# A change to a kernel

A Trainium2 kernel in raw Bass. Each change is traced through the code before it is run; then its result is given, and at the end why.

## The inputs

The reference program's inputs, by name, type and shape:

~~~text
x: float32 [1, 256, 512]
ctx_512: float32 [1, 4096, 128]
L0_xattn_Wq: float32 [2048, 512]
L0_xattn_w_kc_q: float32 [16, 128, 384]
L0_xattn_w_kc_kv: float32 [16, 128, 128]
L0_xattn_W_qr: float32 [16, 384, 64]
L0_xattn_W_kr: float32 [16, 128, 64]
L0_xattn_Wo: float32 [512, 2048]
L0_attn_ln_w: float32 [512]
L0_attn_ln_b: float32 [512]
L0_attn_W_in: float32 [512, 1536]
L0_attn_W_out: float32 [512, 512]
L0_ffn_w1: float32 [1408, 512]
L0_ffn_w2: float32 [512, 1408]
L0_ffn_w3: float32 [1408, 512]
~~~

## The kernel

This version passes the check below. Parts that the changes do not touch are left out, as marked.

~~~python
import concourse.bass as bass
from concourse import mybir
from contextlib import ExitStack
TOK = 256
TT = TOK // 128
DM = 512
DK = DM // 128
KEYS = 4096
DC = 128
XH = 16
HK = 128
DCQ = 384
QC = DCQ // 128
RR = 64
AH = 16
DH = DM // AH
ROT = DH // 2
HPG = 128 // DH
FG = DM // 128
FF = 1408
# ... lines 21 to 23 left out
def program(nc, x_in, ctxT, kcos, ksin, qcos, qsin, wq, wkcq, wqr, wkr, wkv, wo,
            ln_w, ln_b, w_q, w_k, w_v, w_out, acos, asin, w1, w2, w3, out):
    f32, f32r, bf16, f16 = mybir.dt.float32, mybir.dt.float32r, mybir.dt.bfloat16, mybir.dt.float16
    ALU, ACT, AX = mybir.AluOpType, mybir.ActivationFunctionType, mybir.AxisListType
    KB = 1024
    EXLAG, LOLAG, AVLAG, CXLAG = 8, 16, 24, 32
    TURN, LAST = 48, 6
    KSCALE, QSCALE, PSCALE = 2.0 ** 15, 2.0 ** 15, 2.0 ** 15
    TINY = 1e-30
    NCH = KEYS // 512
    SPLIT_STEPS = (12, 14, 16, 17, 18, 19, 20, 21, 22, 23)
    PRODUCT_STEPS = (18, 19, 20, 21, 22, 23)
    EARLY = NCH
    STEPS = XH + 6
    QKV_BANK = ((4, 2, 3), (5, 6, 3))
    HPARTS = ((0, 6 * 128), (6 * 128, FF))
    ASCALE = float(DH) ** -0.5
    WPIECES = 8
    UNITS = AH // 2
    ctx = ExitStack()
    with ctx:
        A = 16512
        B = A + 64 * KB
        C = B + 32 * KB
        D = C + 32 * KB
        EF = D + 32 * KB
        G = EF + 28 * KB
        def at(name, offset, shape, dt=f32):
            return nc.alloc_sbuf_tensor_at(name, shape, dt, offset=offset)
        WQG = 4
        wkcq_sb = at("wkcq_sb", A, [128, 2, WQG, DCQ])
# ... lines 55 to 70 stand in the diff
        KH = at("KH", B + 16 * KB, [128, KEYS], f16)
        KL = at("KL", B + 24 * KB, [128, KEYS], f16)
        split = at("split", C, [128, 4, 16, 2, 128], f16)
        QF = at("QF", D, [128, XH, TOK])
        pT16 = at("pT16", EF, [128, 4, 8, 2, 128], f16)
        wkv_sb = at("wkv_sb", EF + 16 * KB, [128, XH, HK])
# ... lines 77 to 80 left out
        wo_sb = [at(f"wo_sb{k}", o, [128, XH // 2, DM]) for k, o in enumerate((B, D + 16 * KB))]
# ... lines 82 to 88 left out
        z1 = at("z1", A + 58 * KB, [128, TT, DM])
        kT = at("kT", D + 16 * KB, [128, FG, TOK])
        v_sb = at("v_sb", C + 16 * KB, [128, TT, DM])
        qT = at("qT", EF + 16 * KB, [128, TT, FG, 128])
# ... lines 93 to 98 stand in the diff
        w1b = at("w1b", EF, [128, DK * FF], bf16)
        w3b = at("w3b", A + 32 * KB, [128, DK * FF], bf16)
        w2b = at("w2b", A + 43 * KB, [128, FC * DM], bf16)
        h2 = at("h2", C, [128, TT, DM])
# ... lines 103 to 109 left out
        def small(name, shape, dt=f32):
            size = 4 if dt == f32 or dt == f32r else 2
            for n in shape[1:]:
                size *= n
            t = at(name, off[0], shape, dt)
            off[0] += (size + 31) // 32 * 32
            return t
# ... lines 117 to 120 left out
        qcur = at("qcur", shared, [128, 3, 2, TOK], f16)
        qscaled = at("qscaled", shared + 3 * KB, [128, TOK])
        ident = small("ident", [128, 128])
        ones = small("ones", [128, 128])
# ... lines 125 to 127 left out
        cT = small("cT", [128, FG, TOK])
        junk = small("junk", [128, FF], bf16)
        qcos_sb = at("qcos_sb", tables, [128, QC * TOK])
# ... lines 131 to 141 left out
        negm = small("negm", [128, 3])
# ... lines 143 to 151 stand in the diff
        qpart, qtotal, qunscale, qrec, qfac = [at(name, EF + 24 * KB + 64 * k, [128, XH]) for k, name in enumerate(
            ("qpart", "qtotal", "qunscale", "qrec", "qfac"))]
# ... lines 154 to 161 stand in the diff
        wscale = small("wscale", [128, 3])
# ... lines 163 to 171 left out
        ps = ctx.enter_context(nc.psum_tensor("ps", [128, 8 * 512], f32))
        def bank(n, a=0, b=512):
            return ps[:, n * 512 + a:n * 512 + b]
        def sem(name):
            return ctx.enter_context(nc.semaphore(name))
        aav_done = sem("aav_done")
        aexp_done = sem("aexp_done")
# ... lines 179 to 184 left out
        cT_done = sem("cT_done")
# ... lines 186 to 193 left out
        dve_chain = sem("dve_chain")
# ... lines 195 to 211 left out
        kh_done = sem("kh_done")
        kl_done = sem("kl_done")
        kmul_done = sem("kmul_done")
        kr_done = sem("kr_done")
# ... lines 216 to 222 stand in the diff
        qtotal_done = sem("qtotal_done")
        qtotal_ps = sem("qtotal_ps")
# ... lines 225 to 234 stand in the diff
        qf_done = sem("qf_done")
        qhk_copied = sem("qhk_copied")
        qhk_done = sem("qhk_done")
# ... lines 238 to 240 left out
        qr_copied = sem("qr_copied")
        qr_done = sem("qr_done")
        qrope_done = sem("qrope_done")
# ... lines 244 to 253 left out
        v_copied = sem("v_copied")
# ... lines 255 to 261 left out
        wkv_in = sem("wkv_in")
# ... lines 263 to 269 stand in the diff
        wo_lo_done = sem("wo_lo_done")
# ... lines 271 to 284 left out
        ctx_in = [sem(f"ctx_in{k}") for k in range(2)]
        wo_in = [sem(f"wo_in{k}") for k in range(4)]
# ... lines 287 to 289 left out
        wqr_in = [sem(f"wqr_in{k}") for k in range(2)]
        wq_in = [sem(f"wq_in{k}") for k in range(XH // WQG)]
        def wait(eng, sem, value):
            if not isinstance(value, int) or value > 0:
                eng.wait_ge(sem, value)
# ... lines 295 to 311 left out
        def wq_pair(w, q):
            first = 2 * q % WQG * HK
            return w[:, 2 * q // WQG % 2, :, first:first + 2 * HK]
        def score_bank(s):
            r, c = s // 8, s % 8 // 2
# ... lines 317 to 322 stand in the diff
            return w[h // (XH // 2)][:, h % (XH // 2), :]
        block = ctx.enter_context(nc.Block())
        @block.sync
        def _(sp):
            def load_wq(g):
                if g >= 2:
                    sp.wait_ge(qhk_done, 2 * (g - 1))
# ... lines 330 to 334 left out
            def load_ctx(n):
                if n >= 2:
# ... lines 337 to 368 stand in the diff
            load_wq(3)
            load_ctx(3)
            load_wkcq(3)
            for n in range(4, NCH):
                load_ctx(n)
            sp.wait_ge(qr_done, XH)
            sp.wait_ge(kl_done, NCH)
            for k in range(4):
                key = slice(k * 1024, (k + 1) * 1024)
# ... lines 378 to 388 stand in the diff
            sp.dma_start(acs[:, :, 1], asin).then_inc(lnp_in, 16)
            def turn_row(r):
                for c in range(4):
# ... lines 392 to 394 left out
                    part = split[:, split_slot(r, c // 2), c % 2 * 8:c % 2 * 8 + 8]
                    sp.dma_start_transpose(pT16[:, c].rearrange("p b x q -> p (b x) q"),
# ... lines 397 to 402 stand in the diff
            sp.dma_start(winv_sb[:, :, :], w_v).then_inc(win_in, 16)
# ... lines 404 to 413 left out
        def _(pool):
# ... lines 415 to 417 left out
            for m in (ident, identb):
                nc.gpsimd.affine_select(out=m[:, :], in_=m[:, :], compare_op=ALU.not_equal, fill=1.0, base=0,
# ... lines 420 to 431 stand in the diff
                    query_sum(p - 2)
# ... lines 433 to 441 stand in the diff
                if p != 3:
                    query_sum(p - 2)
            def head_queries(h):
                k = (h + 2) % 3
                pool.wait_ge(qfac_done, 1 if h < 2 else 2)
                wait(pool, scores_done, 8 * (h - 2))
                nc.gpsimd.tensor_scalar(qscaled[:, :], QF[:, h, :], qfac[:, h:h + 1], None, ALU.mult).then_inc(qscaled_done, 1)
# ... lines 449 to 495 left out
        def _(pe):
# ... lines 497 to 500 left out
            def token_transposes(src, first, count):
# ... lines 502 to 505 left out
                last.then_inc(count, 1)
# ... lines 507 to 510 left out
            pe.wait_ge(const_done, 4)
# ... lines 512 to 518 stand in the diff
                for a in range(2):
                    last = nc.tensor.matmul(bank(n % 2, a * TOK, (a + 1) * TOK), wkv_sb[:, 2 * n + a, :],
                                            ctx_c[:, 2 * n + a, :], start=True, stop=True)
                last.then_inc(ctxl_ps, 1)
# ... lines 523 to 532 left out
            def attention_step(i, s):
                if active(i, s, 0):
# ... lines 535 to 560 left out
                    if j % 2 == 1:
                        last.then_inc(scores_done, 1)
                if active(i, s, AVLAG):
                    row, r = row_of(i, s, AVLAG)
                    b = (s - AVLAG) % 8
# ... lines 566 to 572 stand in the diff
                        pe.wait_ge(pt_in[b // 2], 16 * row + 16)
# ... lines 574 to 579 left out
                    last.then_inc(av_done, 1)
# ... lines 581 to 584 left out
            def query_total(k):
# ... lines 586 to 592 stand in the diff
            token_transposes(z0, 0, zT_done)
            for p in range(STEPS):
                if p % 2 == 0 and p < XH:
                    q = p // 2
                    wait(pe, qhk_copied, q)
# ... lines 598 to 612 left out
                if 0 <= h < XH:
# ... lines 614 to 616 left out
                    wait(pe, qrot_done, 5 * (h - 1))
                    for c in range(QC):
                        o = (2 + h % 2 * 2) * 512 + c * TOK
# ... lines 620 to 658 stand in the diff
                    if t == 0 and h == XH // 2:
# ... lines 660 to 663 left out
            def weight_sum(j, dst):
                pe.wait_ge(wtot_done, j + 1)
                nc.tensor.matmul(dst, ones[:, :], wtot[:, j:j + 1], start=True, stop=True).then_inc(wsum_done, 1)
# ... lines 667 to 697 left out
            def head_scores(v):
# ... lines 699 to 703 left out
                if v == 1:
                    pe.wait_ge(wmean_done, 1)
                wait(pe, aexp_done, 4 * (v - 1))
                for t in range(TT):
                    for x in range(2):
                        part = slice((first + x) * DH, (first + x + 1) * DH)
                        last = nc.tensor.matmul(bank(4 + v % 2 * 2 + x, t * TOK, (t + 1) * TOK), qT[part, t, g, :],
# ... lines 711 to 718 stand in the diff
                            o = (k * TT + t) * 128
                            last = nc.tensor.transpose(bank(x, o, o + 128), prob[:, v % 4, x, t, k * 128:(k + 1) * 128],
                                                       ident[:, :])
# ... lines 722 to 741 stand in the diff
            head_scores(1)
            for v in range(UNITS):
                head_transposes(v)
# ... lines 745 to 754 stand in the diff
            pe.wait_ge(wout_in, 16)
            for t in range(TT):
                pe.wait_ge(x2_done, t + 1)
# ... lines 758 to 764 stand in the diff
            def quantised_transposes(t):
                pe.wait_ge(h2b_done, t + 1)
                for c in range(DK):
                    last = nc.tensor.transpose(bank(6 + t).bitcast(bf16)[:, c * 128:(c + 1) * 128],
                                               h2b[:, t, c * 128:(c + 1) * 128], identb[:, :])
                last.then_inc(h2T_ps, 1)
# ... lines 771 to 814 left out
        def _(act):
# ... lines 816 to 831 left out
            for p in range(STEPS):
                if p % 2 == 1 and p + 3 < XH:
                    query_weight_high((p + 3) // 2)
                if p % 2 == 0 and p < XH:
# ... lines 836 to 874 stand in the diff
            def accumulator_copy(row, par):
                act.wait_ge(av_done, 8 * row + 8)
                wait(act, ctxc_done, row - 1)
                nc.scalar.activation(acc[:, par].rearrange("p x q -> p (x q)"), bank(6 + par, 0, 256), ACT.Identity,
                                     scale=unscale[:, 0:1]).then_inc(acc_copied, 1)
            def attention_step(i, s):
                if s % 8 in (0, 1) and active(i, s, EXLAG):
                    row, r = row_of(i, s, EXLAG)
                    k, half = r % 3, s % 8
                    if half == 0:
                        act.wait_ge(negm_done, row + 1)
                    part = rows[:, k, half * 2048:(half + 1) * 2048]
                    nc.scalar.activation(part, part, ACT.Exp, bias=negm[:, k:k + 1],
                                         accum_out=zpart[:, k, half:half + 1]).then_inc(exp_done, 1)
                if s % 8 == 2 and active(i, s, CXLAG):
                    row, r = row_of(i, s, CXLAG)
                    accumulator_copy(row, r % 2)
                if s % 8 in (3, 4) and active(i, s, EXLAG):
                    row, r = row_of(i, s, EXLAG)
                    k, half = r % 3, s % 8 - 3
                    if half == 0:
                        act.wait_ge(rz_done, row + 1)
                    if isinstance(i, int) and row == 0:
                        act.wait_ge(qr_done, XH)
                    for c in range(2 * half, 2 * half + 2):
                        wait(act, pt_in[c], 16 * (row - 1))
                    nc.scalar.activation(split[:, split_slot(r, half), :, 0, :], rows[:, k, half * 2048:(half + 1) * 2048].rearrange(
                        "p (b k) -> p b k", k=128), ACT.Identity, scale=rz[:, k:k + 1]).then_inc(hi_done, 1)
                if last_turn(i) and s % 2 == 1 and 3 <= s < XH + 1:
                    context_high(s // 2 - 1)
                if last_turn(i) and s in SPLIT_STEPS:
                    output_weight_high(SPLIT_STEPS.index(s))
# ... lines 907 to 951 left out
            nc.scalar.activation(warm[:, 1:2], ones[:, 0:1], ACT.Exp).then_inc(warm_done, 1)
            abs_sum(1, 3)
            def exponentials(v):
                act.wait_ge(anm_done, v + 1)
                wait(act, apT_done, 2 * (v - 3))
                for x in range(2):
# ... lines 958 to 965 stand in the diff
                nc.scalar.activation(pT[:, v % 2 * 2 + 1].rearrange("p k t -> p (k t)"), bank(1), ACT.Copy)\
                    .then_inc(pT_done[1], 1)
            exponentials(0)
            for v in range(UNITS):
# ... lines 970 to 995 left out
        def _(dve):
            chain = [0]
            def link(ins):
                chain[0] += 1
                ins.then_inc(dve_chain, 1)
                dve.wait_ge(dve_chain, chain[0])
            roots, variances = [0], [0]
            def layernorm(src, dst, first=0, end=TT, in_psum=None, copied=None):
# ... lines 1004 to 1018 left out
                for t in range(first, end):
                    nc.vector.scalar_tensor_tensor(out=nt[:, t:t + 1], in0=rs[:, t:t + 1], scalar=ve[:, t:t + 1],
                                                   in1=rs[:, t:t + 1], op0=ALU.mult, op1=ALU.mult).then_inc(dve_chain, 1)
                chain[0] += end - first
                dve.wait_ge(dve_chain, chain[0])
                link(nc.vector.tensor_scalar(nt[:, tiles], nt[:, tiles], -0.5, 1.5, ALU.mult, ALU.add))
                link(nc.vector.tensor_tensor(rs[:, tiles], rs[:, tiles], nt[:, tiles], ALU.mult))
                for t in range(first, end):
                    if copied is not None:
# ... lines 1028 to 1035 stand in the diff
                dve.wait_ge(wq_hi_done, q + 1)
                nc.vector.tensor_tensor(wq_pair(wq_lo, q), wq_pair(wq_sb, q), wq_hi[q % 2][:, :, :].bitcast(f32),
                                        ALU.subtract).then_inc(wq_lo_done, 1)
# ... lines 1039 to 1051 left out
            def output_weight_low(h):
                dve.wait_ge(wo_hi_done, h + 1)
                nc.vector.tensor_tensor(wo_part(wo_lo, h), wo_part(wo_sb, h), wo_hi[:, h, :].bitcast(f32),
                                        ALU.subtract).then_inc(wo_lo_done, 1)
            def row_scale(row, k):
                dve.wait_ge(exp_done, 2 * row + 2)
                nc.vector.tensor_scalar(zsum[:, k:k + 1], zpart[:, k, 0:1], zpart[:, k, 1:2], 1.0 / PSCALE, ALU.add, ALU.mult)\
                    .then_inc(zsum_done, 1)
# ... lines 1060 to 1079 stand in the diff
                dve.wait_ge(qtotal_ps, k + 1)
                link(nc.vector.tensor_scalar(qunscale[:, a:b], bank((1, 7)[k], 0, b - a), TINY, 1.0 / QSCALE, ALU.max, ALU.mult))
                link(nc.vector.reciprocal(qrec[:, a:b], qunscale[:, a:b]))
                nc.vector.tensor_scalar(qfac[:, a:b], qrec[:, a:b], kinv[:, 0:1], None, ALU.mult).then_inc(qfac_done, 1)
            def attention_step(i, s):
                if s % 8 in (0, 2) and active(i, s, LOLAG):
                    row, r = row_of(i, s, LOLAG)
                    k, half = r % 3, s % 8 // 2
                    dve.wait_ge(hi_done, 2 * row + half + 1)
                    nc.vector.scalar_tensor_tensor(out=split[:, split_slot(r, half), :, 1, :],
                                                   in0=rows[:, k, half * 2048:(half + 1) * 2048].rearrange("p (b k) -> p b k", k=128),
                                                   scalar=rz[:, k:k + 1], in1=split[:, split_slot(r, half), :, 0, :],
                                                   op0=ALU.mult, op1=ALU.subtract).then_inc(lo_done, 1)
                if s % 2 == 1 and active(i, s, 0):
                    row, r = row_of(i, s, 0)
                    k, c = r % 3, s % 8 // 2
                    n = 4 * row + c
                    dve.wait_ge(scores_done, n + 1)
                    if isinstance(i, int) and i < 2:
                        if s == 33:
                            dve.wait_ge(qhk_done, XH // 2)
                        if s == 41:
                            dve.wait_ge(kh_done, NCH)
                            dve.wait_ge(kl_done, NCH)
                        if s == 1:
                            dve.wait_ge(qbig_done, XH)
                    nc.vector.tensor_scalar(rows[:, k, c * 1024:(c + 1) * 1024],
                                            ps[:, score_bank(s) * 512:(score_bank(s) + 2) * 512], qback[:, r // 2:r // 2 + 1], None,
                                            ALU.mult, ALU.max, accum_out=mx[:, k, c:c + 1]).then_inc(row_copied, 1)
                    if c == 3:
                        dve.wait_ge(row_copied, n + 1)
                        nc.vector.tensor_reduce(negm[:, k:k + 1], mx[:, k, :], AX.X, ALU.max, negate=True)\
                            .then_inc(negm_done, 1)
                if s % 8 == 3 and active(i, s, EXLAG):
                    row, r = row_of(i, s, EXLAG)
                    row_scale(row, r % 3)
                if last_turn(i) and s % 2 == 1 and 3 <= s < XH + 1:
                    context_low(s // 2 - 1)
                if last_turn(i) and s in SPLIT_STEPS:
                    output_weight_low(SPLIT_STEPS.index(s))
            for p in range(STEPS):
# ... lines 1121 to 1123 left out
                if 0 <= h < XH:
# ... lines 1125 to 1133 stand in the diff
                                                qsin_sb[:, a * TOK:(a + 1) * TOK], ALU.mult).then_inc(qrot_done, 1)
                    for a, b in ((0, 64), (64, 0)):
                        nc.vector.tensor_tensor(qrot[a:a + 64, h % 2, 2 * TOK:], ps[b:b + 64, o + 2 * TOK:o + 3 * TOK],
                                                qsin_sb[b:b + 64, 2 * TOK:], ALU.mult).then_inc(qrot_done, 1)
                if p % 2 == 0 and 0 <= (p - 4) // 2 < NCH:
                    n = (p - 4) // 2
# ... lines 1140 to 1167 stand in the diff
            for h in range(len(SPLIT_STEPS), XH):
# ... lines 1169 to 1171 left out
            for t in range(TT):
                dve.wait_ge(xo_done, t + 1)
                nc.vector.tensor_tensor(x_sb[:, t, :], bank(2 + t), x_sb[:, t, :], ALU.add).then_inc(x1_done, 1)
# ... lines 1175 to 1198 left out
            def weight_scale(j, src):
                dve.wait_ge(wsum_done, j + 1)
                nc.vector.tensor_scalar(wmean[:, j:j + 1], src, 1.0 / (FF * DM), EPS, ALU.mult, ALU.max)\
                    .then_inc(wmean_done, 1)
                dve.wait_ge(wmean_done, j + 1)
                nc.vector.reciprocal(wscale[:, j:j + 1], wmean[:, j:j + 1]).then_inc(wscale_done, 1)
# ... lines 1205 to 1213 left out
            weight_scale(0, bank(7, 0, 1))
# ... lines 1215 to 1226 stand in the diff
                src = ps[:, b * 512:(b + 2) * 512].rearrange("p (a k) -> p a k", a=4)
                nc.vector.tensor_reduce(anm[:, v, :], src, AX.X, ALU.max, negate=True).then_inc(anm_done, 1)
            def probabilities_out(v):
# ... lines 1230 to 1238 stand in the diff
            value_copies(1)
            maxima(0)
# ... lines 1241 to 1259 stand in the diff
                link(nc.vector.tensor_reduce(amax[:, t:t + 1], src, AX.X, ALU.max, apply_absolute_value=True))
                link(nc.vector.tensor_scalar(dequant, amax[:, t:t + 1], EPS, 1.0 / 127.0, ALU.max, ALU.mult))
                link(nc.vector.reciprocal(qscale[:, t:t + 1], dequant))
                link(nc.vector.tensor_scalar(src, src, qscale[:, t:t + 1], MAGIC, ALU.mult, ALU.add))
                nc.vector.tensor_scalar(dst, src, MAGIC, 127.0, ALU.subtract, ALU.min).then_inc(done, 1)
# ... lines 1265 to 1363 left out
~~~

## The check

Each version is built for the chip and then run in the instruction-level simulator with its race detector on. The run must end, and the outputs must be finite and agree with the reference within bounds. A version can fail by a data race, a semaphore race, a deadlock, NaN or inf, wrong values, a read of memory that it has not written, or a refusal by the build. The simulator fills memory that was never written with NaN and refuses most reads of bytes that still belong to an earlier tile.

## Change 1, to the kernel above

~~~diff
--- before.py
+++ after.py
@@ -55,16 +55,17 @@
         wq_sb = at("wq_sb", A + 16 * KB, [128, 2, DK, WQG * HK])
         wq_lo = at("wq_lo", A + 16 * KB, [128, 2, DK, WQG * HK], f32r)
         stage = at("stage", A + 36 * KB, [128, 2, 3, 512])
-        qrope = at("qrope", A + 48 * KB, [128, 2, QC * TOK])
-        qrot = at("qrot", A + 54 * KB, [128, 2, QC * TOK])
+        qrot = at("qrot", A + 48 * KB, [128, 2, QC * TOK])
         hT_lo = at("hT_lo", A + 60 * KB, [128, DK, TOK], f32r)
         qhk = at("qhk", B, [128, XH, TOK])
-        wqr_sb = at("wqr_sb", C, [128, 2, XH // 2 * QC, 2 * RR])
+        wqr_sb = at("wqr_sb", C, [128, 2, XH // 2 * QC, RR])
+        qrope = at("qrope", C + 12 * KB, [128, 4, QC * TOK])
         wq_hi = [at(f"wq_hi{k}", C + (24 + 4 * k) * KB, [128, DK, 2 * HK], f32r) for k in range(2)]
         keys = at("keys", D + 16 * KB, [128, KEYS])
         qrT = at("qrT", EF, [128, 2, TOK])
-        absolute = at("absolute", EF + 4 * KB, [128, KEYS // 2], bf16)
-        wkr_sb = at("wkr_sb", EF + 16 * KB, [128, XH, DC])
+        absolute = at("absolute", EF + 4 * KB, [128, 512], bf16)
+        qabsolute = at("qabsolute", EF + 6 * KB, [128, TOK], bf16)
+        wkr_sb = at("wkr_sb", EF + 16 * KB, [128, XH // 2, DC])
         rows = at("rows", A, [128, 3, KEYS])
         VH = at("VH", A + 48 * KB, [128, KEYS // 128, 128], f16)
         VL = at("VL", A + 56 * KB, [128, KEYS // 128, 128], f16)
@@ -93,6 +94,7 @@
         qkn = at("qkn", EF + 20 * KB, [128, TT, 2, DM])
         prob = at("prob", C, [128, 4, 2, TT, TOK])
         pT = at("pT", B + 23 * KB, [128, 4, TT, TOK])
+        arz = at("arz", EF + 24 * KB, [128, 2, TOK])
         w1_sb = at("w1_sb", A + 32 * KB, [128, DK * FF])
         w3_sb = at("w3_sb", A, [128, DK * FF])
         w2_sb = at("w2_sb", B, [128, FC * DM])
@@ -143,9 +145,8 @@
         zpart = small("zpart", [128, 3, 2])
         zsum = small("zsum", [128, 3])
         rz = small("rz", [128, 3])
-        kpart = small("kpart", [128, 2])
+        kpart = small("kpart", [128, NCH])
         ksum = small("ksum", [128, 1])
-        kswap = small("kswap", [128, 1])
         kinv = small("kinv", [128, 1])
         kscale = small("kscale", [128, 1])
         unscale = small("unscale", [128, 1])
@@ -154,8 +155,6 @@
         qback = small("qback", [128, 3])
         lnp = small("lnp", [128, 2, DK])
         anm = small("anm", [128, 8, HPG])
-        az = small("az", [128, 8, HPG])
-        arz = small("arz", [128, 8, HPG])
         wpart = small("wpart", [128, 3, 4])
         wtot = small("wtot", [128, 3])
         wmean = small("wmean", [128, 3])
@@ -216,7 +215,6 @@
         lnp_in = sem("lnp_in")
         lo_done = sem("lo_done")
         kabs_done = sem("kabs_done")
-        keys_in = sem("keys_in")
         kscale_done = sem("kscale_done")
         qpart_done = sem("qpart_done")
         qscaled_done = sem("qscaled_done")
@@ -225,10 +223,9 @@
         qfac_done = sem("qfac_done")
         v_in = sem("v_in")
         negm_done = sem("negm_done")
-        pads_zero = sem("pads_zero")
-        prob_done = sem("prob_done")
         qT_done = sem("qT_done")
         qabs_done = sem("qabs_done")
+        qabs_read = sem("qabs_read")
         qbig_done = sem("qbig_done")
         qcur_done = sem("qcur_done")
         qcur_first = sem("qcur_first")
@@ -263,7 +260,6 @@
         wq_hi_done = sem("wq_hi_done")
         wq_lo_done = sem("wq_lo_done")
         wkr_in = sem("wkr_in")
-        wkr_zero = sem("wkr_zero")
         wmagic_done = sem("wmagic_done")
         wmean_done = sem("wmean_done")
         wo_hi_done = sem("wo_hi_done")
@@ -317,6 +313,8 @@
             return (r + 2 + c) % 3 * 2
         def last_turn(i):
             return isinstance(i, int) and i == LAST
+        def absorbed(a):
+            return bank(6, TOK, 2 * TOK) if a == 0 else bank(7, 0, TOK)
         def split_slot(r, half):
             return r % 2 * 2 + half
         def wo_part(w, h):
@@ -337,32 +335,28 @@
                     sp.wait_ge(kr_done, n - 1)
                 blk = slice(n * 512, (n + 1) * 512)
                 s = stage[:, n % 2]
+                sp.dma_start(keys[:, blk], ctxT[:, blk]).then_inc(ctx_in[n % 2], 16)
                 sp.dma_start(s[0:64, 0], ctxT[64:128, blk]).then_inc(ctx_in[n % 2], 16)
                 sp.dma_start(s[64:128, 0], ctxT[0:64, blk]).then_inc(ctx_in[n % 2], 16)
                 sp.dma_start(s[:, 1], kcos[:, blk]).then_inc(ctx_in[n % 2], 16)
                 sp.dma_start(s[:, 2], ksin[:, blk]).then_inc(ctx_in[n % 2], 16)
             def load_wqr(k):
                 part = slice(k * XH // 4 * QC, (k + 1) * XH // 4 * QC)
-                sp.dma_start(wqr_sb[:, 0, part, 0:RR], wqr[:, 0, part]).then_inc(wqr_in[k], 16)
-                sp.dma_start(wqr_sb[:, 1, part, RR:], wqr[:, 1, part]).then_inc(wqr_in[k], 16)
+                sp.dma_start(wqr_sb[:, 0, part], wqr[:, 0, part]).then_inc(wqr_in[k], 16)
+                sp.dma_start(wqr_sb[:, 1, part], wqr[:, 1, part]).then_inc(wqr_in[k], 16)
             sp.dma_start(x_sb[:, :, :], x_in.rearrange("(t p) d -> p t d", p=128)).then_inc(x_loaded, 16)
             load_wq(0)
             load_wkcq(0)
             sp.dma_start(qcos_sb[:, :], qcos).then_inc(qtab_in, 16)
             sp.dma_start(qsin_sb[:, :], qsin).then_inc(qtab_in, 16)
             load_wq(1)
-            sp.wait_ge(pads_zero, 2)
             load_wqr(0)
-            for k in range(2):
-                half_keys = slice(k * KEYS // 2, (k + 1) * KEYS // 2)
-                sp.dma_start(keys[:, half_keys], ctxT[:, half_keys]).then_inc(keys_in, 16)
             load_ctx(0)
-            sp.wait_ge(wkr_zero, 2)
-            sp.dma_start(wkr_sb[0:RR, 0::2, :], wkr[:, 0::2]).then_inc(wkr_in, 16)
-            sp.dma_start(wkr_sb[RR:, 1::2, :], wkr[:, 1::2]).then_inc(wkr_in, 16)
+            sp.dma_start(wkr_sb[0:RR], wkr[:, 0::2]).then_inc(wkr_in, 16)
+            sp.dma_start(wkr_sb[RR:], wkr[:, 1::2]).then_inc(wkr_in, 16)
             load_wkcq(1)
+            load_ctx(1)
             load_wq(2)
-            load_ctx(1)
             load_wkcq(2)
             load_ctx(2)
             load_wqr(1)
@@ -378,11 +372,7 @@
                 sp.dma_start_transpose(VH[:, 8 * k:8 * k + 8, :], KH[:, key]).then_inc(v_in, 16)
                 sp.dma_start_transpose(VL[:, 8 * k:8 * k + 8, :], KL[:, key]).then_inc(v_in, 16)
             sp.wait_ge(qabs_done, XH // 2)
-            sp.dma_start(wkv_sb[:, :, :], wkv).then_inc(wkv_in, 16)
             sp.wait_ge(qbig_done, XH)
-            for k in range(4):
-                part = slice(k % 2 * XH // 4, (k % 2 + 1) * XH // 4)
-                sp.dma_start(wo_sb[k // 2][:, part, :], wo[:, k * XH // 4:(k + 1) * XH // 4, :]).then_inc(wo_in[k], 16)
             sp.dma_start(lnp[:, 0], ln_w).then_inc(lnp_in, 16)
             sp.dma_start(lnp[:, 1], ln_b).then_inc(lnp_in, 16)
             sp.dma_start(acs[:, :, 0], acos).then_inc(lnp_in, 16)
@@ -397,6 +387,11 @@
                                            part.rearrange("p b x k -> p (b x k)")).then_inc(pt_in[c], 16)
             for r in range(2 * XH):
                 turn_row(r)
+                if 1 <= r <= XH:
+                    sp.dma_start(wo_part(wo_sb, r - 1), wo[:, r - 1, :]).then_inc(wo_in[(r - 1) // 4], 16)
+                if XH + 2 <= r < XH + 6:
+                    heads = slice((r - XH - 2) * XH // 4, (r - XH - 1) * XH // 4)
+                    sp.dma_start(wkv_sb[:, heads, :], wkv[:, heads, :]).then_inc(wkv_in, 16)
             sp.wait_ge(av_done, 16 * XH)
             sp.dma_start(wink_sb[:, :, :], w_k).then_inc(win_in, 16)
             sp.dma_start(winq_sb[:, :, :], w_q).then_inc(win_in, 16)
@@ -420,12 +415,10 @@
                                         pattern=[[-1, 128]], channel_multiplier=1).then_inc(const_done, 1)
             nc.gpsimd.memset(ones[:, :], 1.0).then_inc(const_done, 1)
             nc.gpsimd.memset(eps[:, :], EPS).then_inc(const_done, 1)
-            nc.gpsimd.memset(wqr_sb[:, 0, :, RR:], 0.0).then_inc(pads_zero, 1)
-            nc.gpsimd.memset(wqr_sb[:, 1, :, 0:RR], 0.0).then_inc(pads_zero, 1)
             def query_sum(h):
                 if 0 <= h < XH:
                     pool.wait_ge(qrot_done, 5 * (h + 1))
-                    nc.gpsimd.tensor_tensor(qrope[:, h % 2], qrope[:, h % 2], qrot[:, h % 2],
+                    nc.gpsimd.tensor_tensor(qrope[:, h % 4], qrope[:, h % 4], qrot[:, h % 2],
                                             ALU.add).then_inc(qrope_done, 1)
             for p in range(STEPS):
                 if p == 3:
@@ -433,9 +426,7 @@
                 if p % 2 == 1 and 0 <= (p - 3) // 2 < NCH:
                     n = (p - 3) // 2
                     s = stage[:, n % 2]
-                    if n == 0:
-                        pool.wait_ge(kabs_done, 2)
-                    pool.wait_ge(ctx_in[n % 2], 64 * (n // 2 + 1))
+                    pool.wait_ge(ctx_in[n % 2], 80 * (n // 2 + 1))
                     key = keys[:, n * 512:(n + 1) * 512]
                     nc.gpsimd.tensor_tensor(key, key, s[:, 1], ALU.mult).then_inc(kmul_done, 1)
                     nc.gpsimd.tensor_tensor(s[:, 0], s[:, 0], s[:, 2], ALU.mult).then_inc(kmul_done, 1)
@@ -512,7 +503,7 @@
             keep_busy(14, 2)
             def value_product(n):
                 if n == 0:
-                    pe.wait_ge(wkv_in, 16)
+                    pe.wait_ge(wkv_in, 64)
                     pe.wait_ge(row_copied, 8 * XH)
                 pe.wait_ge(ctxc_done, 4 * n + 4)
                 wait(pe, ctxl_lo_done, n - 1)
@@ -566,7 +557,7 @@
                     if isinstance(i, int) and row == 0 and b == 0:
                         pe.wait_ge(v_in, 16 * 8)
                         pe.wait_ge(qfac_done, 2)
-                        pe.wait_ge(qf_done, XH // 2)
+                        pe.wait_ge(qf_done, XH)
                     if b == 0:
                         wait(pe, acc_copied, row - 1)
                     if b % 2 == 0:
@@ -586,7 +577,7 @@
                 heads = ((0, 2), (2, XH))[k]
                 pe.wait_ge(qtotal_done, k + 1)
                 if k == 1:
-                    pe.wait_ge(qf_done, XH // 2)
+                    pe.wait_ge(qpart_done, XH)
                 nc.tensor.matmul(bank((1, 7)[k], 0, heads[1] - heads[0]), ones[:, :], qtotal[:, heads[0]:heads[1]],
                                  start=True, stop=True).then_inc(qtotal_ps, 1)
             pe.wait_ge(z_done, TT)
@@ -620,39 +611,35 @@
                         last = nc.tensor.matmul(ps[:, o:o + TOK], wkcq_sb[:, h // WQG % 2, h % WQG, c * 128:(c + 1) * 128],
                                                 qhk[:, h, :], start=True, stop=True)
                     last.then_inc(qbig_done, 1)
-                if p in (XH + 3, XH + 4):
-                    attention_step(0, 32 + 2 * (p - XH) - 4)
-                    attention_step(0, 32 + 2 * (p - XH) - 3)
-                if p == 8:
-                    query_total(0)
-                h = p - 4
-                if 0 <= h < XH:
+                h = p - 5
+                if h % 2 == 0 and 0 <= h < XH:
                     if h % (XH // 2) == 0:
                         pe.wait_ge(wqr_in[h // (XH // 2)], 32)
-                    pe.wait_ge(qrope_done, h + 1)
-                    if h % 2 == 0:
-                        wait(pe, qr_copied, h // 2)
+                    pe.wait_ge(qrope_done, h + 2)
+                    wait(pe, qpart_done, h - 1)
                     for c in range(QC):
-                        last = nc.tensor.matmul(bank(6, 0, TOK), wqr_sb[:, h % 2, h // 2 * QC + c, :],
-                                                qrope[:, h % 2, c * TOK:(c + 1) * TOK],
-                                                start=(h % 2 == 0 and c == 0), stop=(h % 2 == 1 and c == QC - 1))
-                    last.then_inc(qr_done, 1)
+                        for a in range(2):
+                            last = nc.tensor.matmul(ps[a * RR:(a + 1) * RR, 6 * 512:6 * 512 + TOK],
+                                                    wqr_sb[:, a, h // 2 * QC + c, :],
+                                                    qrope[:, (h + a) % 4, c * TOK:(c + 1) * TOK],
+                                                    start=(c == 0), stop=(c == QC - 1))
+                    last.then_inc(qr_done, 2)
                 n = p - 6
                 if n >= 0 and n % 2 == 0 and n < XH:
                     if n == 0:
                         pe.wait_ge(wkr_in, 32)
                     pe.wait_ge(qr_copied, n // 2 + 1)
-                    wait(pe, qf_done, n // 2)
+                    wait(pe, qpart_done, n)
                     for a in range(2):
-                        last = nc.tensor.matmul(bank(7, a * TOK, (a + 1) * TOK), wkr_sb[:, n + a, :], qrT[:, n // 2 % 2, :],
+                        part = slice(a * RR, (a + 1) * RR)
+                        last = nc.tensor.matmul(absorbed(a), wkr_sb[part, n // 2, :], qrT[part, n // 2 % 2, :],
                                                 start=True, stop=True)
                     last.then_inc(qabs_done, 1)
-                if p == XH + 1:
-                    attention_step(0, 32)
-                    attention_step(0, 33)
-            attention_step(0, 38)
-            query_total(1)
-            attention_step(0, 39)
+            query_total(0)
+            for s in range(TURN - 16, TURN - 16 + EARLY):
+                if s == TURN - 16 + EARLY - 2:
+                    query_total(1)
+                attention_step(0, s)
             attention_loop(pe, attention_step, EARLY, AVLAG)
             for t in range(TT):
                 for h in range(len(PRODUCT_STEPS) if t == 0 else 0, XH):
@@ -711,8 +698,8 @@
                                                 kT[part, g, :], start=True, stop=True, tile_position=((first + x) * DH, 0))
                 last.then_inc(ascore_done, 1)
             def head_transposes(v):
-                pe.wait_ge(prob_done, 4 * (v + 1))
                 for x in range(2):
+                    pe.wait_ge(aexp_done, 4 * v + 2 * x + 2)
                     wait(pe, pT_done[x], v)
                     for k in range(TT):
                         for t in range(TT):
@@ -722,20 +709,23 @@
                     last.then_inc(apT_done, 1)
             def head_products(v):
                 g, first = v // 2, v % 2 * 2
-                if first == 0:
-                    wait(pe, cT_done, g - 1)
-                    if g == 0:
-                        pe.wait_ge(v_copied, 2)
-                    if g % 2 == 0:
-                        pe.wait_ge(wmean_done, g // 2 + 2)
+                wait(pe, cT_done, v - 1)
+                if v == 0:
+                    pe.wait_ge(v_copied, 2)
+                if v in (0, 4):
+                    pe.wait_ge(wmean_done, v // 4 + 2)
                 for x in range(2):
                     pe.wait_ge(pT_done[x], v + 1)
+                o = (2 + v % 2) * 512 + g % 2 * TOK
                 for k in range(TT):
                     for x in range(2):
                         a = first + x
-                        o = (2 + g % 2) * 512
-                        last = nc.tensor.matmul(ps[a * DH:(a + 1) * DH, o:o + TOK],
-                                                v_sb[:, k, (4 * g + a) * DH:(4 * g + a + 1) * DH], pT[:, a, k, :],
+                        nc.tensor.matmul(ps[a * DH:(a + 1) * DH, o:o + TOK],
+                                         v_sb[:, k, (4 * g + a) * DH:(4 * g + a + 1) * DH], pT[:, a, k, :],
+                                         start=(k == 0), stop=(k == TT - 1), tile_position=(0, a * DH))
+                    for x in range(2):
+                        a = 2 - first + x
+                        last = nc.tensor.matmul(ps[a * DH:(a + 1) * DH, o:o + TOK], ones[:, 0:DH], pT[:, first + x, k, :],
                                                 start=(k == 0), stop=(k == TT - 1), tile_position=(0, a * DH))
                 last.then_inc(aav_done, 1)
             head_scores(0)
@@ -745,10 +735,10 @@
                 if v + 2 < UNITS:
                     head_scores(v + 2)
                 if v == 0:
-                    weight_sum(1, bank(2, TOK, TOK + 1))
+                    weight_sum(1, bank(2, 0, 1))
                 if v == 4:
-                    pe.wait_ge(cT_done, 1)
-                    weight_sum(2, bank(2, TOK, TOK + 1))
+                    pe.wait_ge(cT_done, 3)
+                    weight_sum(2, bank(2, 0, 1))
                 if v >= 1:
                     head_products(v - 1)
             head_products(UNITS - 1)
@@ -758,7 +748,7 @@
                 nc.tensor.matmul(bank(6 + t), ident[:, :], x_sb[:, t, :], start=True, stop=False)
                 for g in range(FG):
                     if t == 0:
-                        pe.wait_ge(cT_done, g + 1)
+                        pe.wait_ge(cT_done, 2 * g + 2)
                     last = nc.tensor.matmul(bank(6 + t), cT[:, g, t * 128:(t + 1) * 128], wout_sb[:, g, :],
                                             start=False, stop=(g == FG - 1))
                 last.then_inc(ao_done, 1)
@@ -836,39 +826,44 @@
                     act.wait_ge(qhk_done, p // 2 + 1)
                     nc.scalar.activation(qhk[:, p:p + 2, :].rearrange("p h t -> p (h t)"), bank(0), ACT.Copy)\
                         .then_inc(qhk_copied, 1)
-                if p == XH - 1:
-                    act.wait_ge(qhk_done, XH // 2)
-                    act.wait_ge(qfac_done, 1)
-                    nc.scalar.activation(qcur[:, 2, 0], QF[:, 0, :], ACT.Identity, scale=qfac[:, 0:1]).then_inc(qcur_first, 1)
-                if p in (1, 2):
-                    act.wait_ge(keys_in, 32)
-                    if p == 2:
-                        act.wait_ge(kabs_done, 1)
-                    nc.scalar.activation(absolute[:, :], keys[:, (p - 1) * KEYS // 2:p * KEYS // 2], ACT.Abs,
-                                         accum_out=kpart[:, p - 1:p]).then_inc(kabs_done, 1)
-                if p % 2 == 0 and 0 <= (p - 4) // 2 < NCH:
-                    n = (p - 4) // 2
-                    act.wait_ge(kr_done, n + 1)
-                    act.wait_ge(kscale_done, 1)
-                    key = slice(n * 512, (n + 1) * 512)
-                    nc.scalar.activation(KH[:, key], keys[:, key], ACT.Identity, scale=kscale[:, 0:1]).then_inc(kh_done, 1)
+                n = p - 6
+                if n >= 0 and n % 2 == 0 and n < XH:
+                    act.wait_ge(qabs_done, n // 2 + 1)
+                    for a in range(2):
+                        nc.scalar.activation(QF[:, n + a, :], absorbed(a), ACT.Copy).then_inc(qf_done, 1)
+                        wait(act, qpart_done, n + a)
+                        nc.scalar.activation(qabsolute[:, :], absorbed(a), ACT.Abs, accum_out=qpart[:, n + a:n + a + 1])\
+                            .then_inc(qpart_done, 1)
                 n = p - 5
                 if n >= 0 and n % 2 == 0 and n < XH:
                     act.wait_ge(qr_done, n + 2)
                     wait(act, qabs_done, n // 2 - 1)
                     nc.scalar.activation(qrT[:, n // 2 % 2, :], bank(6, 0, TOK), ACT.Copy).then_inc(qr_copied, 1)
-                n = p - 6
-                if n >= 0 and n % 2 == 0 and n < XH:
-                    act.wait_ge(qabs_done, n // 2 + 1)
-                    nc.scalar.activation(QF[:, n:n + 2, :].rearrange("p h t -> p (h t)"), bank(7), ACT.Copy)\
-                        .then_inc(qf_done, 1)
+                if p % 2 == 0 and 0 <= (p - 4) // 2 < NCH:
+                    n = (p - 4) // 2
+                    act.wait_ge(kr_done, n + 1)
+                    wait(act, kabs_done, n)
+                    key = slice(n * 512, (n + 1) * 512)
+                    nc.scalar.activation(absolute[:, :], keys[:, key], ACT.Abs, accum_out=kpart[:, n:n + 1])\
+                        .then_inc(kabs_done, 1)
+            def key_high(n):
+                act.wait_ge(kscale_done, 1)
+                key = slice(n * 512, (n + 1) * 512)
+                nc.scalar.activation(KH[:, key], keys[:, key], ACT.Identity, scale=kscale[:, 0:1]).then_inc(kh_done, 1)
+            key_high(0)
+            key_high(1)
+            act.wait_ge(qhk_done, XH // 2)
+            act.wait_ge(qfac_done, 1)
+            nc.scalar.activation(qcur[:, 2, 0], QF[:, 0, :], ACT.Identity, scale=qfac[:, 0:1]).then_inc(qcur_first, 1)
+            for n in range(2, NCH):
+                key_high(n)
             def context_high(n):
                 act.wait_ge(ctxl_ps, n + 1)
                 nc.scalar.activation(ctxl_hi[:, 2 * n:2 * n + 2, :].rearrange("p h t -> p (h t)"), bank(n % 2), ACT.Copy)\
                     .then_inc(ctxl_hi_done, 1)
             def output_weight_high(h):
                 if h % 4 == 0:
-                    act.wait_ge(wo_in[h // 4], 16)
+                    act.wait_ge(wo_in[h // 4], 64)
                 if h in (0, XH // 2):
                     act.wait_ge(lo_done, 4 * XH - 4 if h == 0 else 4 * XH - 2)
                 nc.scalar.activation(wo_hi[:, h, :], wo_part(wo_sb, h), ACT.Copy).then_inc(wo_hi_done, 1)
@@ -958,8 +953,7 @@
                     for t in range(TT):
                         k = 2 * x + t
                         nc.scalar.activation(prob[:, v % 4, x, t, :], bank(4 + v % 2 * 2 + x, t * TOK, (t + 1) * TOK),
-                                             ACT.Exp, bias=anm[:, v, k:k + 1],
-                                             accum_out=az[:, v, k:k + 1]).then_inc(aexp_done, 1)
+                                             ACT.Exp, bias=anm[:, v, k:k + 1]).then_inc(aexp_done, 1)
             def probabilities_out(v):
                 act.wait_ge(apT_done, 2 * v + 2)
                 wait(act, aav_done, v - 1)
@@ -1028,8 +1022,6 @@
                         dve.wait_ge(copied, t + 1)
                     nc.vector.tensor_scalar(dst[:, t, :], src[:, t, :], mv[:, t, 0:1], rs[:, t:t + 1],
                                             ALU.subtract, ALU.mult).then_inc(z_done, 1)
-            nc.vector.memset(wkr_sb[RR:, 0::2, :], 0.0).then_inc(wkr_zero, 1)
-            nc.vector.memset(wkr_sb[0:RR, 1::2, :], 0.0).then_inc(wkr_zero, 1)
             dve.wait_ge(x_loaded, 16)
             layernorm(x_sb, z0)
             def query_weight_low(q):
@@ -1060,20 +1052,15 @@
                 dve.wait_ge(zsum_done, row + 1)
                 nc.vector.reciprocal(rz[:, k:k + 1], zsum[:, k:k + 1]).then_inc(rz_done, 1)
             def key_scale():
-                dve.wait_ge(kabs_done, 2)
-                link(nc.vector.tensor_tensor(ksum[:, :], kpart[:, 0:1], kpart[:, 1:2], ALU.add))
-                nc.vector.tensor_copy(kswap[0:64, :], ksum[64:128, :]).then_inc(dve_chain, 1)
-                nc.vector.tensor_copy(kswap[64:128, :], ksum[0:64, :]).then_inc(dve_chain, 1)
-                chain[0] += 2
-                dve.wait_ge(dve_chain, chain[0])
-                link(nc.vector.tensor_tensor(ksum[:, :], ksum[:, :], kswap[:, :], ALU.add))
+                dve.wait_ge(kabs_done, NCH)
+                link(nc.vector.tensor_reduce(ksum[:, :], kpart[:, :], AX.X, ALU.add))
                 link(nc.vector.tensor_scalar(kinv[:, :], ksum[:, :], TINY, 1.0 / KSCALE, ALU.max, ALU.mult))
                 nc.vector.reciprocal(kscale[:, :], kinv[:, :]).then_inc(kscale_done, 1)
                 nc.vector.tensor_scalar(unscale[:, :], kinv[:, :], 1.0 / PSCALE, None, ALU.mult).then_inc(kscale_done, 1)
                 dve.wait_ge(kscale_done, 2)
             def query_part(k):
                 heads = slice(*((0, 2), (2, XH))[k])
-                dve.wait_ge(qpart_done, (1, XH // 2)[k])
+                dve.wait_ge(qpart_done, (2, XH)[k])
                 nc.vector.tensor_scalar(qtotal[:, heads], qpart[:, heads], kinv[:, 0:1], None, ALU.mult).then_inc(qtotal_done, 1)
             def query_factor(k):
                 a, b = ((0, 2), (2, XH))[k]
@@ -1125,9 +1112,10 @@
                     if h == 0:
                         dve.wait_ge(qtab_in, 32)
                     dve.wait_ge(qbig_done, h + 1)
-                    wait(dve, qr_done, h - 1)
+                    wait(dve, qr_done, h - 3)
+                    wait(dve, qrope_done, h - 1)
                     o = (2 + h % 2 * 2) * 512
-                    nc.vector.tensor_tensor(qrope[:, h % 2], ps[:, o:o + QC * TOK], qcos_sb[:, :], ALU.mult)\
+                    nc.vector.tensor_tensor(qrope[:, h % 4], ps[:, o:o + QC * TOK], qcos_sb[:, :], ALU.mult)\
                         .then_inc(qrot_done, 1)
                     for a, b in ((0, 1), (1, 0)):
                         nc.vector.tensor_tensor(qrot[:, h % 2, a * TOK:(a + 1) * TOK], ps[:, o + b * TOK:o + (b + 1) * TOK],
@@ -1140,28 +1128,30 @@
                     dve.wait_ge(kmul_done, 2 * n + 2)
                     key = slice(n * 512, (n + 1) * 512)
                     nc.vector.tensor_tensor(keys[:, key], keys[:, key], stage[:, n % 2, 0], ALU.add).then_inc(kr_done, 1)
-                    if n == 0:
-                        key_scale()
-                    dve.wait_ge(kh_done, n + 1)
-                    nc.vector.scalar_tensor_tensor(out=KL[:, key], in0=keys[:, key], scalar=kscale[:, 0:1], in1=KH[:, key],
-                                                   op0=ALU.mult, op1=ALU.subtract).then_inc(kl_done, 1)
-                if p in (XH + 2, XH + 3, XH + 4):
-                    attention_step(0, 32 + 2 * (p - XH) - 3)
-                n = p - 6
-                if n >= 0 and n % 2 == 0 and n < XH:
-                    dve.wait_ge(qf_done, n // 2 + 1)
-                    nc.vector.tensor_reduce(qpart[:, n:n + 2], QF[:, n:n + 2, :], AX.X, ALU.add,
-                                            apply_absolute_value=True).then_inc(qpart_done, 1)
-                if p == 7:
-                    query_part(0)
-                if p == 9:
-                    query_factor(0)
-                    link(nc.vector.tensor_copy(qback[:, 2:3], qunscale[:, 0:1]))
-                if p == XH:
-                    dve.wait_ge(qcur_first, 1)
-                    nc.vector.scalar_tensor_tensor(out=qcur[:, 2, 1], in0=QF[:, 0, :], scalar=qfac[:, 0:1], in1=qcur[:, 2, 0],
-                                                   op0=ALU.mult, op1=ALU.subtract).then_inc(qcur_first, 2)
+            def key_low(n):
+                key = slice(n * 512, (n + 1) * 512)
+                dve.wait_ge(kh_done, n + 1)
+                nc.vector.scalar_tensor_tensor(out=KL[:, key], in0=keys[:, key], scalar=kscale[:, 0:1], in1=KH[:, key],
+                                               op0=ALU.mult, op1=ALU.subtract).then_inc(kl_done, 1)
+            key_scale()
+            query_part(0)
+            key_low(0)
+            query_factor(0)
+            link(nc.vector.tensor_copy(qback[:, 2:3], qunscale[:, 0:1]))
+            key_low(1)
+            dve.wait_ge(qcur_first, 1)
+            nc.vector.scalar_tensor_tensor(out=qcur[:, 2, 1], in0=QF[:, 0, :], scalar=qfac[:, 0:1], in1=qcur[:, 2, 0],
+                                           op0=ALU.mult, op1=ALU.subtract).then_inc(qcur_first, 2)
+            key_low(2)
+            key_low(3)
+            attention_step(0, 33)
             query_part(1)
+            key_low(4)
+            key_low(5)
+            attention_step(0, 35)
+            key_low(6)
+            key_low(7)
+            attention_step(0, 37)
             attention_step(0, 39)
             query_factor(1)
             attention_loop(dve, attention_step, EARLY, AVLAG)
@@ -1215,12 +1205,6 @@
             rotate(1, 1)
             key_copies(0)
             key_copies(1)
-            def normalise(v):
-                dve.wait_ge(aexp_done, 4 * (v + 1))
-                link(nc.vector.reciprocal(arz[:, v, :], az[:, v, :]))
-                for k in range(4):
-                    part = prob[:, v % 4, k // 2, k % 2, :]
-                    nc.vector.tensor_scalar(part, part, arz[:, v, k:k + 1], None, ALU.mult).then_inc(prob_done, 1)
             def maxima(v):
                 dve.wait_ge(ascore_done, v + 1)
                 b = 4 + v % 2 * 2
@@ -1230,9 +1214,13 @@
                 dve.wait_ge(apT_done, 2 * v + 1)
                 wait(dve, aav_done, v - 1)
                 nc.vector.tensor_copy(pT[:, v % 2 * 2].rearrange("p k t -> p (k t)"), bank(0)).then_inc(pT_done[0], 1)
-            def context_copy(g):
-                dve.wait_ge(aav_done, 2 * g + 2)
-                nc.vector.tensor_copy(cT[:, g, :], bank(2 + g % 2, 0, TOK)).then_inc(cT_done, 1)
+            def context_out(v):
+                g, own, other = v // 2, v % 2 * 64, 64 - v % 2 * 64
+                o = (2 + v % 2) * 512 + g % 2 * TOK
+                dve.wait_ge(aav_done, v + 1)
+                link(nc.vector.reciprocal(arz[own:own + 64, v % 2, :], ps[other:other + 64, o:o + TOK]))
+                nc.vector.tensor_tensor(cT[own:own + 64, g, :], ps[own:own + 64, o:o + TOK], arz[own:own + 64, v % 2, :],
+                                        ALU.mult).then_inc(cT_done, 1)
             def clip(j, wb):
                 dve.wait_ge(wround_done, WPIECES * (j + 1))
                 nc.vector.tensor_scalar(wb[:, :], wb[:, :], 1.0, -1.0, ALU.min, ALU.max).then_inc(wclip_done, 1)
@@ -1241,19 +1229,18 @@
             maxima(1)
             weight_total(1)
             for v in range(UNITS):
-                normalise(v)
+                probabilities_out(v)
+                if v in (0, 4):
+                    weight_scale(v // 4 + 1, bank(2, 0, 1))
                 if v + 2 < UNITS:
                     maxima(v + 2)
                 if v == 3:
                     weight_total(2)
-                if v in (0, 4):
-                    weight_scale(v // 4 + 1, bank(2, TOK, TOK + 1))
-                probabilities_out(v)
                 if v == 5:
                     clip(0, w1b)
-                if v >= 3 and v % 2 == 1:
-                    context_copy(v // 2 - 1)
-            context_copy(FG - 1)
+                if v >= 1:
+                    context_out(v - 1)
+            context_out(UNITS - 1)
             clip(1, w3b)
             clip(2, w2b)
             def quantise(src, dst, dequant, t, done):
~~~

### Trace

1. Hunks in order.
 - Layout: `qrot` moves to A+48K; `wqr_sb` halves to 12 KB at C; `qrope` gets four slots at C+12K; `absolute` shrinks; `qabsolute` is new at EF+6K; `wkr_sb` halves; `arz` moves to EF+24K; `kpart` becomes [128,8]; `kswap` and `az` go.
 - Semaphores: `keys_in`, `pads_zero`, `wkr_zero`, `prob_done` go; `qabs_read` is added with no printed use.
 - SP: keys load per block (`ctx_in` 80 per trip), no pads, `wo` per head, `wkv` in four pieces.
 - Pool: `qrope` modulo 4.
 - PE: paired `wqr` product into two halves of bank 6; absorption into banks 6 and 7; early scores after the loop; attention sums through `ones`.
 - ACT: QF copy plus Abs sum, key sums per block, `key_high` after the loop, exponentials without sums.
 - DVE: key scale after the loop, `key_low`, `context_out`.

2. Layout. `wqr_sb` is 2·24·64·4 = 12288 bytes, C to C+12K. `qrope` is 4·768·4 = 12288, C+12K to C+24K, where `wq_hi0` starts. `qrot` is 6 KB, A+48K to A+54K. `stage` ends at A+48K. `split` covers all of C, but ACT's row 0 writes wait on `qr_done, XH`, after the last read of `wqr_sb` and `qrope`. `VH` over `qrot` is also behind `qr_done, XH` on SP; Pool's last `qrot` read precedes that. `wkr_sb` is 4 KB at EF+16K, and `wkv` is loaded after `qabs_done, XH // 2`. Small tensors shrink. Closed.

3. Does anything read removed zero padding? `wqr_sb[:, a, ...]` has every byte loaded by two DMAs per part, with `wqr_in[k], 32`. `wkr_sb[0:RR]` and `wkr_sb[RR:]` fill both halves, each [64,8,128], with `wkr_in, 32`. No unwritten read.

4. Key loads. Five DMAs give 80 per trip; Pool waits `80 * (n // 2 + 1)`. Trip 0 uses slot 0 at 80, trip 2 slot 0 at 160, trip 7 slot 1 at 320. The refill of a slot waits `kr_done, n - 1`, so trip 2 follows DVE's add of trip 0. No DMA of the next fill is in flight while a wait is pending.

5. `qrope` and `qrot` reuse. DVE head 4 rewrites slot 0 behind `qr_done, 1`, met only by 2, when pair (0,1) has been read. Head 6 needs 3, met by 4, pair (2,3). Head 15 needs 12, which covers pair (10,11). `qrot` slot h%2 waits `qrope_done, h - 1`, which is head h-2's sum. Pool head 1 is summed at p=3, so PE's `qrope_done, h + 2` at p=5 can be met. Closed.

6. The `wqr` product interleaves two accumulation groups in bank 6, columns 0:256. Does one start clear the other? Group 0 writes partitions 0–63, group 1 writes 64–127. The Trainium skill's PSUM page makes the clearing per bank and 32-partition quadrant, so the groups are independent. Both finish within one step, before the absorption's start in bank 6 at the next even p.

7. Absorption uses K=64 at partitions 0 and 64, two row tiles. The TensorE and PSUM rule forbids different row tiles of one tiling mode in one bank and quadrant together; `absorbed` gives bank 6 to a=0 and bank 7 to a=1, so this closes. Start partitions 0 and 64 are legal tile positions. No `tile_position` is passed; whether the builder derives it is not shown.

8. Banks 6 and 7 against ACT. At p=5 PE writes qr, and ACT copies it (`qr_copied` 1). At p=6 PE waits that and writes both absorbed halves. ACT copies and sums a=0 (`qpart_done` 1), then a=1 (2). At p=7 PE's h=2 waits `qpart_done, 1`: bank 6 is free and ACT is only in bank 7. At p=8 n=2 waits `qpart_done, 2` and `qr_copied` 2. Last trips: h=14 at p=19 needs 13, n=14 at p=20 needs 14. No collision from the Abs reads.

9. The QF copy increments `qf_done`, yet PE and DVE wait on `qpart_done`. Can the copy still be reading PSUM, or QF still be unwritten for Pool? The Abs follows the copy on ACT, whose queue is strict FIFO by the skill. It states in-order completion in so many words only for TensorE's matmuls. A detector that tracks every instruction apart could object; this is a residual doubt. QF's own readers come much later, behind `qfac_done`.

10. Scale. `kpart` column n is summed after rope for its 512 keys; all eight are reduced. The scale is per partition and applied to roped keys, and `qfac` multiplies by `kinv`, so products agree. |key|·2^15/sum is at most 32768, within f16. The half swap is no longer needed because the sum itself is taken after rope.

11. End of the loop, searched for a cycle. `kabs_done` 8 is reached at ACT p=18. DVE `key_scale` and `query_part(0)` release PE `query_total(0)`. ACT `key_high(0)`, `key_high(1)` need only `kscale_done`. DVE `key_low(0)`, `query_factor(0)`, `key_low(1)`, then `qcur_first` from ACT after `qfac_done` 1. PE steps 32–37 use key chunks 0–5. DVE step 33 comes after `key_low(3)`, `query_part(1)` before PE's total at step 38, step 39 last, `query_factor(1)` after it. All advance. The attention score waits are left out. `query_total(1)` in bank 7 follows `qpart_done, XH`, and AV waits `qfac_done, 2`.

12. Deferred loads. `wo_part(wo_sb, r - 1)` for r=1 and 16 gives heads 0 and 15; each `wo_in` collects four 16s and ACT waits 64. Bytes at B were `qhk`, freed by `qbig_done, XH`; D+16K were keys, freed by `kl_done, NCH`. `wkv` is four pieces, 64, matching PE.

13. Attention sums. For v=0, values go to partitions 0–63 and sums of `pT[:, 0]`, `pT[:, 1]` to 64–127 of bank 2. For v=1, own is 64 and sums sit at 0–63 of bank 3. Each quadrant has its own start at k=0. `head_products(v)` waits `cT_done, v - 1`, so `context_out(v-2)` has left that bank. `context_out` has one PSUM tensor input per instruction, a linked reciprocal, and a nonzero sum.

14. `weight_sum(1, bank(2, 0, 1))` precedes products 0, which wait `wmean_done, 2`. `weight_sum(2)` at v=4 waits `cT_done, 3`, and context 2 is issued at DVE v=3. Products 4 wait `wmean_done, 3`. DVE's scale now precedes `maxima(v + 2)`, but PE issues the sum without needing that maxima. For v=7, `aav_done, 8` and PE's `2 * g + 2` = 8 agree.

15. `arz` at EF+24K overlaps `qkn` (EF+20K to EF+28K). Its first write follows `aav_done, 1`, after scores built from qT and kT. PE's reads of `qkn` feed those earlier copies. The exact transposes are left out; nothing printed reads `qkn` later. `head_transposes` waits `aexp_done` 4v+2 and 4v+4, matching two exponentials per x.

16. Weighing: no printed line gives a fault. The riskiest new access is bank 6 shared between the `wqr` product and `absorbed(0)`, closed by `wait(pe, qpart_done, h - 1)`. Residual risk lies in step 9 and the hidden tile position. The forecast is a pass.

Verdict before the run: it passes the check (chance of passing: 71 in 100).

### Result

The version passed the check. It also gave the right result on a Trainium2 chip.

## Why change 1 passed

A near version failed with a data race:

~~~text
PsumBankConflict: PSUM bank conflict (core 0): PE WRITE(ps) and the earlier DVE READ(ps) both use PSUM bank 2, partitions 64-95, and nothing orders them: the earlier instruction is DVE instruction #511 and engine PE is only synchronized with DVE instructions through #509.
Prior Instruction I-4927 : DVE Reciprocal wait:S[aav_done]>=1 out=[dt.float32@arz_94_set:[[512, 64], [1, 256]]] in=[dt.float32@ps_set+263168:[[4096, 64], [1, 256]]]  update:S[dve_chain]++1
[cut]
~~~

From that version to this one:

~~~diff
--- before.py
+++ after.py
@@ -710,5 +710,5 @@
             def head_products(v):
                 g, first = v // 2, v % 2 * 2
-                wait(pe, cT_done, v - 3)
+                wait(pe, cT_done, v - 1)
                 if v == 0:
                     pe.wait_ge(v_copied, 2)
@@ -717,5 +717,5 @@
                 for x in range(2):
                     pe.wait_ge(pT_done[x], v + 1)
-                o = (2 + g % 2) * 512 + v % 2 * TOK
+                o = (2 + v % 2) * 512 + g % 2 * TOK
                 for k in range(TT):
                     for x in range(2):
@@ -738,5 +738,5 @@
                     weight_sum(1, bank(2, 0, 1))
                 if v == 4:
-                    pe.wait_ge(cT_done, 2)
+                    pe.wait_ge(cT_done, 3)
                     weight_sum(2, bank(2, 0, 1))
                 if v >= 1:
@@ -1217,5 +1217,5 @@
             def context_out(v):
                 g, own, other = v // 2, v % 2 * 64, 64 - v % 2 * 64
-                o = (2 + g % 2) * 512 + v % 2 * TOK
+                o = (2 + v % 2) * 512 + g % 2 * TOK
                 dve.wait_ge(aav_done, v + 1)
                 link(nc.vector.reciprocal(arz[own:own + 64, v % 2, :], ps[other:other + 64, o:o + TOK]))
~~~

The change folds the softmax sums into `head_products`, so `context_out` now reads values and sums from PSUM while PE continues to the next unit.

Two lines keep the reader and the next writer of a bank apart. `o = (2 + v % 2) * 512 + g % 2 * TOK` alternates banks 2 and 3. `wait(pe, cT_done, v - 1)` holds a bank's next writer, unit v, until `context_out(v - 2)` has ended: unit 2 needs 1, unit 7 needs 6.

The near version had `o = (2 + g % 2) * 512 + v % 2 * TOK` and `wait(pe, cT_done, v - 3)`. Units 0 and 1 then shared bank 2, and unit 1 waited for no `cT_done`. Its message names DVE `Reciprocal` after `aav_done>=1`, reading 64 partitions of bank 2: `context_out(0)` on partitions 64 to 127. The PE instruction is cut; it is likely unit 1's product at a=2, partitions 64-95.

Disjoint columns do not help. The deciding rule, in the message and on the Trainium skill's PSUM page, is that two engines must not touch one bank and quadrant unordered. The new layout is the edit that removes this fault: in the old one `v - 1` still lets unit 1 through (that mix was not run). In the new one `pe.wait_ge(pT_done[x], v + 1)` already puts unit v behind `probabilities_out(v)`, which follows `context_out(v - 2)` in the DVE queue, so `v - 1` states an order that the checker, which counts DVE instructions in queue order, probably has already. The third edit, `pe.wait_ge(cT_done, 3)`, keeps `weight_sum(2, bank(2, 0, 1))` behind `context_out(2)`, which now reads bank 2. The near version was not run on a chip; the skill page expects `PSUM_COLLISION` if the accesses overlap.

The trace in hindsight. The forecast was right. Step 13 decided it: "`context_out(v-2)` has left that bank" recounts correctly, since `cT_done` at v - 1 covers units 0 to v - 2. Step 16 ranked bank 6 as riskiest, while the near version broke in bank 2; step 13 had closed that place. The pass settles for the checker the doubt of step 9 about the QF copy behind the Abs, and that of step 7 about the underived `tile_position`. The hidden score waits of step 11 and the transposes of step 15 rested on left-out lines.

To carry over. When a change makes a second engine read a PSUM accumulator while PE moves on, map each unit to its bank and check that the next PE write to that bank and quadrant waits for the reader's last instruction, whatever columns they use.
